# A change to a kernel

A Trainium2 kernel in raw Bass. Each change is traced through the code before it is run; then its result is given, and at the end why.

## The inputs

From the reference program:

~~~python
kernel_name = 'mk_dlrm_tower_d1_rec_r8_107fd1'
~~~

The reference program's inputs, by name, type and shape:

~~~text
dense_ctx: float32 [2048, 16]
ids: int32 [2048, 39]
tbl_0: float32 [125000, 64]
tbl_1: float32 [1250, 64]
tbl_2: float32 [1000, 64]
tbl_3: float32 [1000, 64]
tbl_4: float32 [1000, 64]
tbl_5: float32 [1000, 64]
tbl_6: float32 [1250, 64]
tbl_7: float32 [1250, 64]
tbl_8: float32 [1250, 64]
tbl_9: float32 [1000, 64]
tbl_10: float32 [1000, 64]
tbl_11: float32 [1250, 64]
tbl_12: float32 [1000, 64]
tbl_13: float32 [125000, 64]
tbl_14: float32 [12500, 64]
tbl_15: float32 [1250, 64]
tbl_16: float32 [1250, 64]
tbl_17: float32 [12500, 64]
tbl_18: float32 [125000, 64]
tbl_19: float32 [1000, 64]
tbl_20: float32 [1250, 64]
tbl_21: float32 [1000, 64]
tbl_22: float32 [12500, 64]
tbl_23: float32 [12500, 64]
tbl_24: float32 [1250, 64]
tbl_25: float32 [1250, 64]
tbl_26: float32 [1000, 64]
tbl_27: float32 [1250, 64]
tbl_28: float32 [1250, 64]
tbl_29: float32 [1250, 64]
tbl_30: float32 [1250, 64]
tbl_31: float32 [1250, 64]
tbl_32: float32 [12500, 64]
tbl_33: float32 [1250, 64]
tbl_34: float32 [1000, 64]
tbl_35: float32 [1250, 64]
tbl_36: float32 [1000, 64]
tbl_37: float32 [12500, 64]
tbl_38: float32 [12500, 64]
W_top1: float32 [144, 512]
b_top1: float32 [512]
W_top2: float32 [512, 256]
b_top2: float32 [256]
W_top3: float32 [256, 1]
L0_rec_inner_w: float32 [128, 39]
~~~

## The kernel

This version passes the check below.

~~~python
from contextlib import ExitStack
import concourse.bass as bass
import numpy as np
from concourse import mybir
F32 = mybir.dt.float32
BF16 = mybir.dt.bfloat16
F16 = mybir.dt.float16
F32R = mybir.dt.float32r
I32 = mybir.dt.int32
ALU = mybir.AluOpType
ACT = mybir.ActivationFunctionType
AX = mybir.AxisListType
P = 128
B, F, E, U = 2048, 39, 64, 128
D, H1, H2 = 16, 512, 256
TB = 128
NB = 2 * TB
STEPS = B // NB
KP = 125
PAIR_CH = [8] * 6 + [10]
PAIRS = len(PAIR_CH)
N_ONEHOT = 2 * PAIRS
MAX_CH = max(PAIR_CH)
PARTS = 3
J = 3
EG = 22
PITCH = J * EG
KT = J * F
UNITS = EG // 2
ORDER = [(g // 2, g % 2, j) for g in range(EG) for j in range(J) if g + EG * j < E]
QUADS = len(ORDER) // 4
FIRST_OF_UNIT = [min(n for n, o in enumerate(ORDER) if o[0] == u) for u in range(UNITS)] + [E]
XR = 4
SQ = 3
OHR = 3
STAGES = 4
HALVES = (slice(0, 4), slice(4, N_ONEHOT))
JOBS = [
    ("look", (0, 0), -0.9), ("look", (0, 1), -0.8), ("mlp", 0, 3), ("look", (1, 0), 3.5),
    ("look", (1, 1), 4.5), ("mlp", 1, 6.5), ("look", (2, 0), 7), ("look", (2, 1), 7),
    ("mlp", 2, 9.5), ("look", (3, 0), 10), ("look", (3, 1), 10.5), ("mlp", 3, 11.5),
    ("look", (4, 0), 12), ("look", (4, 1), 12.5), ("look", (5, 0), 13.5), ("look", (5, 1), 13.5),
    ("look", (6, 0), 15.5), ("look", (6, 1), 17),
]
assert len(JOBS) % 2 == 0
START = -4
TURN_AT = [-1.2, -1.2] + [2 * u - 4.3 for u in range(2, UNITS)]
TURN_LAG = 0.2
HIGH_LAG = -0.1
LOW_LAG = 0.5
QUAD_AT = [2 * ORDER[4 * q + 3][0] + ORDER[4 * q + 3][1] for q in range(QUADS)]
SQUARE_LAG = 0.1
ADD_LAG = 0.6
JOB_LAG = 0.4
FILL_LAG = 0.6
READ_LAG = -0.2
HOT_LEAD = 2.7
HOT_AT = [at - HOT_LEAD for kind, what, at in JOBS if kind == "look" and what[1] == 0]
CAST_AT = max(HOT_AT) + 1
def mlp_jobs(s):
    for n, (kind, part, at) in enumerate(JOBS):
        if kind == "mlp":
            yield n, max(at, EG - 0.6) if part >= 2 and isinstance(s, int) and s == STEPS - 1 else at
def last_in_ring(n, ring, slot):
    return max(m for m in range(n) if m % ring == slot)
def timetable(rows, s):
    steps = [(at + k * EG, k, name, n) for k in (-1, 0, 1) for at, name, n in rows(s + k)
             if START <= at + k * EG < START + EG]
    return [step[1:] for step in sorted(steps, key=lambda step: step[0])]
LOOKS = 2 * PAIRS
MLP_READS = [2, 4, 6, 7]
MLPS = MLP_READS[-1]
def build(nc, tables, ids, ids_by_field, dense_t, w_t, w1, b1, w2, b2, w3, out):
    with ExitStack() as ctx:
        def sb(name, shape, dt):
            return ctx.enter_context(nc.sbuf_tensor(name, shape, dt))
        def pb(name, shape, dt):
            return ctx.enter_context(nc.psum_tensor(name, shape, dt))
        def sem(name):
            return ctx.enter_context(nc.semaphore(name))
        x_all = sb("x_all", [P, 4, F * PITCH], F32)
        x = [x_all[:, k, :] for k in range(4)]
        x_slots = [t.rearrange("p (f c) -> p f c", c=PITCH) for t in x]
        stage = [x_all[0:KP, 2:4, :].rearrange("p k c -> p (k c)")[:, k * 2 * MAX_CH * E:][:, 0:2 * ch * E]
                 .rearrange("p (q c e) -> p q c e", q=2, c=ch)
                 for k, ch in [(n % STAGES, ch) for n, ch in enumerate(PAIR_CH)]]
        idx = [sb(f"idx{k}", [P, F], I32) for k in range(4)]
        idb = sb("idb", [KP, N_ONEHOT, NB], I32)
        idh = sb("idh", [KP, N_ONEHOT, NB], F16)
        onehot = [sb(f"onehot{k}", [KP, MAX_CH, 2, NB], BF16) for k in range(OHR)]
        table = [sb(f"table{k}", [KP, 2, ch, PARTS, E], BF16) for k, ch in enumerate(PAIR_CH)]
        row_no = {ch: sb(f"row_no{ch}", [KP, ch], F32) for ch in sorted(set(PAIR_CH))}
        xh = sb("xh", [KT, XR, 2, NB], F32R)
        xl = sb("xl", [KT, XR, 2, NB], F32R)
        wj = [sb(f"wj{j}", [KT, U], F32) for j in range(J)]
        wjh = [sb(f"wjh{j}", [KT, U], F32R) for j in range(J)]
        wjl = [sb(f"wjl{j}", [KT, U], F32R) for j in range(J)]
        ident = sb("ident", [P, P], F32)
        ones = sb("ones", [P, P], F32)
        sq = [sb(f"sq{k}", [P, 4 * NB], F32) for k in range(SQ)]
        acc_all = sb("acc_all", [P, 2, 4 * NB], F32)
        acc = [acc_all[:, k, :] for k in range(2)]
        z = [sb(f"z{k}", [P, NB], F32) for k in range(2)]
        dense = sb("dense", [P, B], F32R)
        dense_f = acc_all[0:D, :, :].rearrange("p k c -> p (k c)")
        y = [sb(f"y{k}", [1, NB], F32) for k in range(2)]
        w1z = sb("w1z", [P, H1], F32)
        w1d = sb("w1d", [P, H1], F32R)
        w2s = sb("w2s", [P, H1 // P, H2], F32)
        w3s = sb("w3s", [P, H2 // P], F32)
        b1s = sb("b1s", [P, H1 // P], F32)
        b2s = sb("b2s", [P, H2 // P], F32)
        h1 = sb("h1", [P, H1 // P, NB], F32)
        w1d_f = h1[0:D, 0:2, :].rearrange("p k c -> p (k c)")
        h2 = sb("h2", [P, H2 // P, NB], F32)
        delta = [pb(f"delta{k}", [P, 4 * NB], F32) for k in range(2)]
        turned = [pb(f"turned{k}", [P, 2, 2, TB], F32) for k in range(2)]
        side = [pb(f"side{k}", [P, 512], F32) for k in range(2)]
        idx_in = [sem(f"idx_in{k}") for k in range(4)]
        gathered = [sem(f"gathered{k}") for k in range(4)]
        idb_in = [sem(f"idb_in{half}") for half in range(2)]
        tables_in = [sem(f"tables_in{k}") for k in range(PAIRS)]
        wj_in = sem("wj_in")
        mlp_in = sem("mlp_in")
        rest_in = sem("rest_in")
        stored = [sem(f"stored{k}") for k in range(2)]
        pads_zero = sem("pads_zero")
        ones_set = sem("ones_set")
        wj_zero = sem("wj_zero")
        dense_zero = sem("dense_zero")
        ident_set = sem("ident_set")
        rows_set = sem("rows_set")
        part1 = sem("part1")
        rest1 = sem("rest1")
        part2 = sem("part2")
        split = sem("split")
        cast = sem("cast")
        hot = sem("hot")
        looked = sem("looked")
        filled = sem("filled")
        turned_up = sem("turned_up")
        xh_ready = sem("xh_ready")
        xl_ready = sem("xl_ready")
        dense_high = sem("dense_high")
        dense_low = sem("dense_low")
        wj_high = sem("wj_high")
        wj_low = sem("wj_low")
        projected = sem("projected")
        squared = sem("squared")
        summed = sem("summed")
        z_ready = sem("z_ready")
        mlp_done = sem("mlp_done")
        mlp_read = sem("mlp_read")
        out_row = out.rearrange("b o -> o b")
        at_units = lambda s: s * UNITS
        at_quads = lambda s: s * QUADS
        at_sums = lambda s: s * (QUADS - 1)
        at_looks = lambda s: (s + 1) * LOOKS
        at_pairs = lambda s: (s + 1) * PAIRS
        at_mlps = lambda s: (s - 1) * 4
        at_reads = lambda s: (s - 1) * MLPS
        def in_range(s, first=0, last=STEPS - 1):
            return not isinstance(s, int) or first <= s <= last
        def wait(eng, semaphore, value):
            if not isinstance(value, int) or value > 0:
                eng.wait_ge(semaphore, value)
        def supersteps(eng, step, first, last):
            assert (last - first) % 2 == 1
            with eng.Fori(0, (last - first + 1) // 2) as i:
                for k in range(2):
                    step(i * 2 + (first + k), (first + k) % 2)
        with nc.Block() as block:
            @block.sync
            def _(sp):
                def load_idx(s, k):
                    sp.dma_start(idx[k][:, :], ids[bass.ds((s * 2 + k % 2) * TB, TB), :]).then_inc(idx_in[k], 16)
                def load_idb(s):
                    for half, fields in enumerate(HALVES):
                        src = ids_by_field[fields, bass.ds(s * NB, NB)]
                        sp.dma_start(idb[:, fields, :], src.partition_broadcast(KP)).then_inc(idb_in[half], 16)
                load_idx(0, 0)
                load_idx(0, 1)
                load_idb(0)
                for k, ch in enumerate(PAIR_CH):
                    if k >= STAGES:
                        sp.wait_ge(split, k - STAGES + 1)
                    for q in range(2):
                        sp.dma_start(stage[k][:, q, :, :], tables[2 * k + q].rearrange("(p c) e -> p c e", c=ch)).then_inc(tables_in[k], 16)
                    if k == STAGES - 1:
                        sp.dma_start(dense_f[:, :], dense_t).then_inc(mlp_in, 16)
                        sp.dma_start(w1d_f[:, :], w1[P:P + D, :]).then_inc(mlp_in, 16)
                        sp.wait_ge(wj_zero, J)
                        for j in range(J):
                            sp.dma_start(wj[j][j:KT:J, :], w_t).then_inc(wj_in, 16)
                load_idx(1, 2)
                load_idx(1, 3)
                sp.wait_ge(cast, 2)
                load_idb(1)
                sp.dma_start(w1z[:, :], w1[0:P, :]).then_inc(rest_in, 16)
                sp.dma_start(w2s[:, :, :], w2.rearrange("(k p) n -> p k n", p=P)).then_inc(rest_in, 16)
                with nc.allow_non_contiguous_dma(reason="small vectors, once"):
                    sp.dma_start(w3s[:, :], w3.rearrange("(k p) o -> p (k o)", p=P)).then_inc(rest_in, 16)
                    sp.dma_start(b1s[:, :], b1.rearrange("(k p) -> p k", p=P)).then_inc(stored[0], 16)
                    sp.dma_start(b2s[:, :], b2.rearrange("(k p) -> p k", p=P)).then_inc(stored[1], 16)
                def step(s, p):
                    for k in (2 * p, 2 * p + 1):
                        sp.wait_ge(gathered[k], (s - p) * (8 * (F - N_ONEHOT)))
                        load_idx(s, k)
                    sp.wait_ge(cast, s * 2)
                    load_idb(s)
                supersteps(sp, step, 2, STEPS - 1)
                sp.wait_ge(cast, STEPS * 2)
                load_idb(STEPS - 1)
                for k in range(2):
                    sp.wait_ge(stored[k], 16 + 16 * (STEPS // 2))
            @block.gpsimd
            def _(pool):
                def gather(s, p, first=False):
                    if not first:
                        pool.wait_ge(turned_up, at_units(s - 1))
                    for k in (2 * p, 2 * p + 1):
                        pool.wait_ge(idx_in[k], 16 if first else s * 8 + (16 - 8 * p))
                        if not first:
                            pool.nop(nofuse=True)
                        for f in range(N_ONEHOT, F):
                            pool.indirect_dma_start(
                                x_slots[k][:, f, 0:E], None, tables[f],
                                bass.IndirectOffsetOnAxis(idx[k][:, f:f + 1], 0),
                            ).then_inc(gathered[k], 16)
                for ch, rows in row_no.items():
                    pool.iota(rows[:, :], [[1, ch]], base=0, channel_multiplier=ch,
                              allow_small_or_imprecise_dtypes=True).then_inc(rows_set, 1)
                pool.wait_ge(ones_set, 1)
                pool.affine_select(ident[:, :], ones[:, :], [[-1, P]], ALU.is_equal, 0.0,
                                   base=0, channel_multiplier=1).then_inc(ident_set, 1)
                gather(0, 0, first=True)
                pool.wait_ge(split, PAIRS)
                gather(1, 1, first=True)
                supersteps(pool, gather, 2, STEPS - 1)
            @block.tensor
            def _(pe):
                def free_bank(s, n):
                    known = isinstance(s, int)
                    for back in range(3):
                        for m in reversed(range(n if back == 0 else len(JOBS))):
                            kind, what = JOBS[m][:2]
                            there = not known or (s - back >= 1 if kind == "mlp" else -1 <= s - back < STEPS - 1)
                            if m % 2 == n % 2 and there:
                                if kind == "look":
                                    pe.wait_ge(filled, at_looks(s - back) + 2 * what[0] + what[1] + 1)
                                else:
                                    pe.wait_ge(mlp_read, at_reads(s - back) + MLP_READS[what])
                                return
                def look_up(s, n, k, h):
                    free_bank(s, n)
                    if h == 0:
                        pe.wait_ge(hot, at_pairs(s) + k + 1)
                    if isinstance(s, int) and s == -1 and h == 0:
                        pe.wait_ge(split, k + 1)
                    for q in range(2):
                        for c in range(PAIR_CH[k]):
                            mm = pe.matmul(side[n % 2][:, q * PARTS * E:(q + 1) * PARTS * E],
                                           onehot[k % OHR][:, c, q, h * TB:(h + 1) * TB],
                                           table[k][:, q, c, :, :].rearrange("p r e -> p (r e)"),
                                           start=c == 0, stop=c == PAIR_CH[k] - 1)
                    mm.then_inc(looked, 1)
                def mlp(s, n, part, p):
                    if part == 0:
                        pe.wait_ge(z_ready, s)
                    free_bank(s, n)
                    bank = side[n % 2]
                    if part < 2:
                        for m in range(2):
                            cols = slice((2 * part + m) * P, (2 * part + m + 1) * P)
                            o = bank[:, m * NB:(m + 1) * NB]
                            pe.matmul(o, w1z[:, cols], z[1 - p][:, :], start=True, stop=False)
                            mm = pe.matmul(o, w1d[:, cols], dense[:, bass.ds((s - 1) * NB, NB)],
                                           start=False, stop=True)
                    elif part == 2:
                        for m in range(2):
                            for k in range(H1 // P):
                                if m == 0:
                                    pe.wait_ge(mlp_read, at_reads(s) + k + 1)
                                mm = pe.matmul(bank[:, m * NB:(m + 1) * NB], w2s[:, k, m * P:(m + 1) * P],
                                               h1[:, k, :], start=k == 0, stop=k == H1 // P - 1)
                    else:
                        for k in range(H2 // P):
                            pe.wait_ge(mlp_read, at_reads(s) + MLP_READS[1] + k + 1)
                            mm = pe.matmul(bank[0:1, 0:NB], w3s[:, k:k + 1], h2[:, k, :],
                                           start=k == 0, stop=k == H2 // P - 1)
                    mm.then_inc(mlp_done, 1)
                def transpose(s, u, p):
                    if u == 0:
                        for k in (2 * p, 2 * p + 1):
                            pe.wait_ge(gathered[k], (s - p + 2) * (8 * (F - N_ONEHOT)))
                        pe.wait_ge(filled, at_looks(s))
                    wait(pe, xl_ready, at_units(s) + (u - 1 if u >= 2 else 0))
                    for g in range(2):
                        for h in range(2):
                            e0 = 2 * u + g
                            mm = pe.transpose(turned[u % 2][0:KT, g, h, :], x[2 * p + h][:, e0:e0 + EG * (KT - 1) + 1:EG],
                                              ident[:, :])
                    mm.then_inc(turned_up, 1)
                def project(s, group):
                    u, g = group // 2, group % 2
                    if g == 0:
                        pe.wait_ge(xl_ready, at_units(s) + u + 1)
                    for n in range(len(ORDER)):
                        if ORDER[n][:2] != (u, g):
                            continue
                        j = ORDER[n][2]
                        quad = n // 4
                        if n % 4 == 0:
                            wait(pe, squared, at_quads(s) + quad - 1)
                        o = delta[quad % 2][:, (n % 4) * NB:(n % 4 + 1) * NB]
                        pe.matmul(o, wjh[j][:, :], xh[:, u % XR, g, :], start=True, stop=False)
                        pe.matmul(o, wjh[j][:, :], xl[:, u % XR, g, :], start=False, stop=False)
                        mm = pe.matmul(o, wjl[j][:, :], xh[:, u % XR, g, :], start=False, stop=True)
                        if n % 4 == 3:
                            mm.then_inc(projected, 1)
                def rows(s):
                    todo = []
                    if in_range(s):
                        todo += [(TURN_AT[u] + TURN_LAG, "transpose", u) for u in range(UNITS)]
                        todo += [(g, "project", g) for g in range(EG)]
                    if in_range(s, last=STEPS - 2):
                        todo += [(at + JOB_LAG, "look up", n) for n, (kind, _, at) in enumerate(JOBS) if kind == "look"]
                    if in_range(s, first=1, last=STEPS):
                        todo += [(at + JOB_LAG, "mlp", n) for n, at in mlp_jobs(s)]
                    return todo
                def step(s, p):
                    for k, name, n in timetable(rows, s):
                        if name == "transpose":
                            transpose(s + k, n, (p + k) % 2)
                        elif name == "project":
                            project(s + k, n)
                        elif name == "look up":
                            look_up(s + k, n, *JOBS[n][1])
                        else:
                            mlp(s + k, n, JOBS[n][1], (p + k) % 2)
                pe.wait_ge(ident_set, 1)
                for n, (kind, what, _) in enumerate(JOBS):
                    if kind == "look":
                        look_up(-1, n, *what)
                pe.wait_ge(pads_zero, 2)
                pe.wait_ge(wj_low, J)
                step(-1, 1)
                step(0, 0)
                pe.wait_ge(pads_zero, 4)
                pe.wait_ge(dense_low, 4)
                pe.wait_ge(rest_in, 16 * 3)
                supersteps(pe, step, 1, STEPS - 2)
                step(STEPS - 1, 1)
                step(STEPS, 0)
            @block.scalar
            def _(act):
                def cast_ids(s, half):
                    fields = HALVES[half]
                    act.wait_ge(idb_in[half], s * 16 + 16)
                    if half == 0:
                        wait(act, hot, at_pairs(s - 1))
                    act.activation(idh[:, fields, :], idb[:, fields, :], ACT.Copy).then_inc(cast, 1)
                def free_xr(s, u):
                    last = u - XR if u >= XR else last_in_ring(UNITS, XR, u % XR)
                    wait(act, projected, at_quads(s if u >= XR else s - 1) + (FIRST_OF_UNIT[last + 1] - 1) // 4 + 1)
                def high_half(s, u):
                    act.wait_ge(turned_up, at_units(s) + u + 1)
                    free_xr(s, u)
                    act.activation(xh[:, u % XR, :, :], turned[u % 2][0:KT, :, :, :].rearrange("p g h b -> p g (h b)"),
                                   ACT.Copy).then_inc(xh_ready, 1)
                def square(s, quad, p):
                    act.wait_ge(projected, at_quads(s) + quad + 1)
                    if quad == 0:
                        to = acc[p]
                    else:
                        wait(act, summed, at_sums(s) + quad - 1 - (SQ - 1))
                        to = sq[(quad - 1) % SQ]
                    act.activation(to[:, :], delta[quad % 2][:, :], ACT.Square).then_inc(squared, 1)
                def read_mlp(s, n, part, p):
                    act.wait_ge(mlp_done, at_mlps(s) + part + 1)
                    bank = side[n % 2]
                    if part < 3:
                        to, bias = ((h1, b1s), (h1, b1s), (h2, b2s))[part]
                        for m in range(2):
                            k = 2 * part + m if part < 2 else m
                            act.activation(to[:, k, :], bank[:, m * NB:(m + 1) * NB], ACT.Relu,
                                           bias=bias[:, k:k + 1]).then_inc(mlp_read, 1)
                    else:
                        act.wait_ge(stored[1 - p], s * 8 + 8 * p)
                        act.activation(y[1 - p][:, :], bank[0:1, 0:NB], ACT.Copy).then_inc(mlp_read, 1)
                        act.wait_ge(mlp_read, at_reads(s) + MLPS)
                        act.dma_start(out_row[:, bass.ds((s - 1) * NB, NB)], y[1 - p][:, :]).then_inc(stored[1 - p], 16)
                def rows(s):
                    todo = []
                    if in_range(s):
                        todo += [(TURN_AT[u] + HIGH_LAG, "high half", u) for u in range(UNITS)]
                        todo += [(QUAD_AT[q] + SQUARE_LAG, "square", q) for q in range(QUADS)]
                    if in_range(s, first=1, last=STEPS):
                        todo += [(at + JOB_LAG + READ_LAG, "read mlp", n) for n, at in mlp_jobs(s)]
                    if in_range(s, last=STEPS - 2):
                        todo += [(CAST_AT + 0.1 * half, "cast ids", half) for half in range(2)]
                    return todo
                def step(s, p):
                    for k, name, n in timetable(rows, s):
                        if name == "high half":
                            high_half(s + k, n)
                        elif name == "square":
                            square(s + k, n, (p + k) % 2)
                        elif name == "read mlp":
                            read_mlp(s + k, n, JOBS[n][1], (p + k) % 2)
                        else:
                            cast_ids(s + k + 2, n)
                cast_ids(0, 0)
                cast_ids(0, 1)
                for k in range(PAIRS + 1):
                    if k < PAIRS:
                        act.wait_ge(tables_in[k], 32)
                        act.activation(table[k][:, :, :, 0, :], stage[k], ACT.Copy).then_inc(part1, 1)
                    if k:
                        act.wait_ge(rest1, k)
                        act.activation(table[k - 1][:, :, :, 1, :], stage[k - 1], ACT.Copy).then_inc(part2, 1)
                    if k == STAGES - 1:
                        act.wait_ge(wj_in, 16 * J)
                        for j in range(J):
                            act.activation(wjh[j][:, :], wj[j][:, :], ACT.Copy).then_inc(wj_high, 1)
                        act.wait_ge(mlp_in, 32)
                        act.wait_ge(dense_zero, 2)
                        act.activation(dense[0:D, :], dense_f[:, :], ACT.Copy).then_inc(dense_high, 1)
                        act.activation(dense[64:64 + D, :], dense_f[:, :], ACT.Copy).then_inc(dense_high, 1)
                        act.activation(w1d[0:D, :], w1d_f[:, :], ACT.Copy).then_inc(dense_high, 1)
                        act.activation(w1d[32:32 + D, :], w1d_f[:, :], ACT.Copy).then_inc(dense_high, 1)
                act.wait_ge(dense_low, 2)
                act.activation(dense[96:96 + D, :], dense[32:32 + D, :].bitcast(F32), ACT.Copy).then_inc(dense_low, 1)
                act.activation(w1d[96:96 + D, :], w1d[64:64 + D, :].bitcast(F32), ACT.Copy).then_inc(dense_low, 1)
                cast_ids(1, 0)
                cast_ids(1, 1)
                step(-1, 1)
                step(0, 0)
                for k in range(2):
                    act.wait_ge(stored[k], 16)
                supersteps(act, step, 1, STEPS - 2)
                step(STEPS - 1, 1)
                step(STEPS, 0)
            @block.vector
            def _(dve):
                def make_hot(s, k):
                    dve.wait_ge(cast, (s + 1) * 2 + (1 if 2 * k + 2 <= HALVES[0].stop else 2))
                    if k >= OHR:
                        dve.wait_ge(looked, at_looks(s) + 2 * (k - OHR) + 2)
                    elif not (isinstance(s, int) and s == -1):
                        dve.wait_ge(looked, at_looks(s - 1) + 2 * last_in_ring(PAIRS, OHR, k) + 2)
                    ch = PAIR_CH[k]
                    for c in range(ch):
                        ins = dve.tensor_scalar(onehot[k % OHR][:, c, :, :], idh[:, 2 * k:2 * k + 2, :],
                                                row_no[ch][:, c:c + 1], None, ALU.is_equal)
                    ins.then_inc(hot, 1)
                def low_half(s, u):
                    dve.wait_ge(xh_ready, at_units(s) + u + 1)
                    dve.tensor_tensor(xl[:, u % XR, :, :], turned[u % 2][0:KT, :, :, :].rearrange("p g h b -> p g (h b)"),
                                      xh[:, u % XR, :, :].bitcast(F32), ALU.subtract).then_inc(xl_ready, 1)
                def fill(s, n, k, h, p):
                    dve.wait_ge(looked, at_looks(s) + 2 * k + h + 1)
                    parts = side[n % 2][:, 0:2 * PARTS * E].rearrange("p (q r e) -> p q e r", q=2, r=PARTS)
                    dve.tensor_reduce(x_slots[2 * p + h][:, 2 * k:2 * k + 2, 0:E], parts, AX.X, ALU.add).then_inc(filled, 1)
                def add(s, quad, p):
                    if quad == 0:
                        return
                    dve.wait_ge(squared, at_quads(s) + quad + 1)
                    if quad > 1:
                        dve.wait_ge(summed, at_sums(s) + quad - 1)
                    dve.tensor_tensor(acc[p][:, :], acc[p][:, :], sq[(quad - 1) % SQ][:, :], ALU.add).then_inc(summed, 1)
                    if quad == QUADS - 1:
                        dve.wait_ge(summed, at_sums(s) + quad)
                        dve.tensor_reduce(z[p][:, :], acc[p][:, :].rearrange("p (e b) -> p b e", e=4), AX.X,
                                          ALU.add).then_inc(z_ready, 1)
                def rows(s):
                    todo = []
                    if in_range(s):
                        todo += [(TURN_AT[u] + LOW_LAG, "low half", u) for u in range(UNITS)]
                        todo += [(QUAD_AT[q] + ADD_LAG, "add", q) for q in range(QUADS)]
                    if in_range(s, last=STEPS - 2):
                        todo += [(at + FILL_LAG, "fill", n) for n, (kind, _, at) in enumerate(JOBS) if kind == "look"]
                        todo += [(HOT_AT[k], "make hot", k) for k in range(PAIRS)]
                    return todo
                def step(s, p):
                    for k, name, n in timetable(rows, s):
                        if name == "low half":
                            low_half(s + k, n)
                        elif name == "add":
                            add(s + k, n, (p + k) % 2)
                        elif name == "fill":
                            fill(s + k, n, *JOBS[n][1], (p + k + 1) % 2)
                        else:
                            make_hot(s + k, n)
                dve.memset(ones[:, :], 1.0).then_inc(ones_set, 1)
                for j in range(J):
                    dve.memset(wj[j][:, :], 0.0).then_inc(wj_zero, 1)
                for t in x_slots[0:2]:
                    dve.memset(t[:, :, E:PITCH], 0.0).then_inc(pads_zero, 1)
                dve.memset(w1d[:, :].bitcast(F32), 0.0).then_inc(dense_zero, 1)
                dve.memset(dense[:, :].bitcast(F32), 0.0).then_inc(dense_zero, 1)
                dve.wait_ge(rows_set, len(row_no))
                make_hot(-1, 0)
                make_hot(-1, 1)
                def fill_first(pair):
                    for n, (kind, what, _) in enumerate(JOBS):
                        if kind == "look" and what[0] == pair:
                            fill(-1, n, *what, 0)
                for k in range(PAIRS + 1):
                    if k < PAIRS:
                        dve.wait_ge(part1, k + 1)
                        dve.tensor_tensor(stage[k], stage[k], table[k][:, :, :, 0, :], ALU.subtract).then_inc(rest1, 1)
                    if k:
                        dve.wait_ge(part2, k)
                        dve.tensor_tensor(table[k - 1][:, :, :, 2, :], stage[k - 1], table[k - 1][:, :, :, 1, :],
                                          ALU.subtract).then_inc(split, 1)
                    if k == PAIRS - 2:
                        dve.wait_ge(wj_high, J)
                        for j in range(J):
                            dve.tensor_tensor(wjl[j][:, :], wj[j][:, :], wjh[j][:, :].bitcast(F32), ALU.subtract).then_inc(wj_low, 1)
                        dve.wait_ge(dense_high, 4)
                        dve.tensor_tensor(dense[32:32 + D, :], dense_f[:, :], dense[0:D, :].bitcast(F32), ALU.subtract).then_inc(dense_low, 1)
                        dve.tensor_tensor(w1d[64:64 + D, :], w1d_f[:, :], w1d[0:D, :].bitcast(F32), ALU.subtract).then_inc(dense_low, 1)
                    if k >= 2:
                        fill_first(k - 2)
                        if k < PAIRS:
                            make_hot(-1, k)
                fill_first(PAIRS - 1)
                dve.wait_ge(split, PAIRS)
                for t in x_slots[2:4]:
                    dve.memset(t[:, :, E:PITCH], 0.0).then_inc(pads_zero, 1)
                step(-1, 1)
                step(0, 0)
                supersteps(dve, step, 1, STEPS - 2)
                step(STEPS - 1, 1)
                step(STEPS, 0)
def kernel(**inputs):
    import concourse.bacc as bacc
    from concourse.bass_utils import run_bass_kernel_spmd as run
    nc = bacc.Bacc("TRN2", target_bir_lowering=False, num_devices=1)
    arrays = {}
    def put(name, a):
        a = np.ascontiguousarray(a)
        arrays[name] = a
        return nc.dram_tensor(name, a.shape, mybir.dt.from_np(a.dtype), kind="ExternalInput").ap()
    small = []
    for ch in PAIR_CH:
        small += [f for f in range(F) if inputs[f"tbl_{f}"].shape[0] == KP * ch and f not in small][:2]
    slots = small + [f for f in range(F) if f not in small]
    ids = np.asarray(inputs["ids"])
    tables = [put(f"tbl_{f}", inputs[f"tbl_{f}"]) for f in slots]
    args = [
        put("ids", ids[:, slots]),
        put("ids_by_field", ids[:, small].T),
        put("dense_t", np.asarray(inputs["dense_ctx"]).T),
        put("w_t", np.asarray(inputs["L0_rec_inner_w"])[:, slots].T),
    ]
    args += [put(n, inputs[n]) for n in ("W_top1", "b_top1", "W_top2", "b_top2", "W_top3")]
    out = nc.dram_tensor("out", (B, 1), F32, kind="ExternalOutput").ap()
    build(nc, tables, *args, out)
    r = run(nc, [arrays], core_ids=[0])
    return r.results[0]["out"]
~~~

## The check

Each version is built for the chip and then run in the instruction-level simulator with its race detector on. The run must end, and the outputs must be finite and agree with the reference within bounds. A version can fail by a data race, a semaphore race, a deadlock, NaN or inf, wrong values, a read of memory that it has not written, or a refusal by the build. The simulator fills memory that was never written with NaN and refuses most reads of bytes that still belong to an earlier tile.

## Change 1, to the kernel above

~~~diff
--- before.py
+++ after.py
@@ -27,12 +27,14 @@
 PITCH = J * EG
 KT = J * F
 UNITS = EG // 2
-ORDER = [(g // 2, g % 2, j) for g in range(EG) for j in range(J) if g + EG * j < E]
-QUADS = len(ORDER) // 4
-FIRST_OF_UNIT = [min(n for n, o in enumerate(ORDER) if o[0] == u) for u in range(UNITS)] + [E]
+ORDER = [(u, j) for u in range(UNITS) for j in range(J) if 2 * u + 1 + EG * j < E]
+QUADS = len(ORDER) // 2
+FIRST_OF_UNIT = [min(n for n, o in enumerate(ORDER) if o[0] == u) for u in range(UNITS)] + [E // 2]
 XR = 4
-SQ = 3
-OHR = 3
+XS = 3
+MOVES = 3 * J
+SQ = 2
+OHR = 2
 STAGES = 4
 HALVES = (slice(0, 4), slice(4, N_ONEHOT))
 JOBS = [
@@ -43,12 +45,14 @@
     ("look", (6, 0), 15.5), ("look", (6, 1), 17),
 ]
 assert len(JOBS) % 2 == 0
-START = -4
-TURN_AT = [-1.2, -1.2] + [2 * u - 4.3 for u in range(2, UNITS)]
+LEAD = 5.2
+START = -6
+TURN_AT = [2 * u - LEAD for u in range(UNITS)]
 TURN_LAG = 0.2
 HIGH_LAG = -0.1
 LOW_LAG = 0.5
-QUAD_AT = [2 * ORDER[4 * q + 3][0] + ORDER[4 * q + 3][1] for q in range(QUADS)]
+PAIR_AT = [2 * u + 0.6 * j for u, j in ORDER]
+QUAD_AT = [PAIR_AT[2 * q + 1] + 0.6 for q in range(QUADS)]
 SQUARE_LAG = 0.1
 ADD_LAG = 0.6
 JOB_LAG = 0.4
@@ -92,9 +96,10 @@
         row_no = {ch: sb(f"row_no{ch}", [KP, ch], F32) for ch in sorted(set(PAIR_CH))}
         xh = sb("xh", [KT, XR, 2, NB], F32R)
         xl = sb("xl", [KT, XR, 2, NB], F32R)
-        wj = [sb(f"wj{j}", [KT, U], F32) for j in range(J)]
-        wjh = [sb(f"wjh{j}", [KT, U], F32R) for j in range(J)]
-        wjl = [sb(f"wjl{j}", [KT, U], F32R) for j in range(J)]
+        xs = [sb(f"xs{k}", [3 * F, J, 2, NB], F32R) for k in range(XS)]
+        w3t = sb("w3t", [3 * F, U], F32)
+        wh3 = sb("wh3", [3 * F, U], F32R)
+        ws = sb("ws", [3 * F, U], F32R)
         ident = sb("ident", [P, P], F32)
         ones = sb("ones", [P, P], F32)
         sq = [sb(f"sq{k}", [P, 4 * NB], F32) for k in range(SQ)]
@@ -126,7 +131,6 @@
         stored = [sem(f"stored{k}") for k in range(2)]
         pads_zero = sem("pads_zero")
         ones_set = sem("ones_set")
-        wj_zero = sem("wj_zero")
         dense_zero = sem("dense_zero")
         ident_set = sem("ident_set")
         rows_set = sem("rows_set")
@@ -143,8 +147,10 @@
         xl_ready = sem("xl_ready")
         dense_high = sem("dense_high")
         dense_low = sem("dense_low")
-        wj_high = sem("wj_high")
-        wj_low = sem("wj_low")
+        stacked = [sem(f"stacked{k}") for k in range(XS)]
+        w_high = sem("w_high")
+        w_low = sem("w_low")
+        w_ready = sem("w_ready")
         projected = sem("projected")
         squared = sem("squared")
         summed = sem("summed")
@@ -159,6 +165,9 @@
         at_pairs = lambda s: (s + 1) * PAIRS
         at_mlps = lambda s: (s - 1) * 4
         at_reads = lambda s: (s - 1) * MLPS
+        def at_stack(s, u):
+            uses = len(range(u % XS, UNITS, XS))
+            return (s * uses + u // XS + 1) * (16 * MOVES)
         def in_range(s, first=0, last=STEPS - 1):
             return not isinstance(s, int) or first <= s <= last
         def wait(eng, semaphore, value):
@@ -189,9 +198,8 @@
                     if k == STAGES - 1:
                         sp.dma_start(dense_f[:, :], dense_t).then_inc(mlp_in, 16)
                         sp.dma_start(w1d_f[:, :], w1[P:P + D, :]).then_inc(mlp_in, 16)
-                        sp.wait_ge(wj_zero, J)
-                        for j in range(J):
-                            sp.dma_start(wj[j][j:KT:J, :], w_t).then_inc(wj_in, 16)
+                        for c in range(3):
+                            sp.dma_start(w3t[c * F:(c + 1) * F, :], w_t).then_inc(wj_in, 16)
                 load_idx(1, 2)
                 load_idx(1, 3)
                 sp.wait_ge(cast, 2)
@@ -202,15 +210,31 @@
                     sp.dma_start(w3s[:, :], w3.rearrange("(k p) o -> p (k o)", p=P)).then_inc(rest_in, 16)
                     sp.dma_start(b1s[:, :], b1.rearrange("(k p) -> p k", p=P)).then_inc(stored[0], 16)
                     sp.dma_start(b2s[:, :], b2.rearrange("(k p) -> p k", p=P)).then_inc(stored[1], 16)
-                def step(s, p):
-                    for k in (2 * p, 2 * p + 1):
-                        sp.wait_ge(gathered[k], (s - p) * (8 * (F - N_ONEHOT)))
-                        load_idx(s, k)
-                    sp.wait_ge(cast, s * 2)
-                    load_idb(s)
-                supersteps(sp, step, 2, STEPS - 1)
-                sp.wait_ge(cast, STEPS * 2)
-                load_idb(STEPS - 1)
+                def restack(s, u):
+                    if u >= XS or not (isinstance(s, int) and s == 0):
+                        last = u - XS if u >= XS else last_in_ring(UNITS, XS, u % XS)
+                        sp.wait_ge(projected, at_quads(s if u >= XS else s - 1) + (FIRST_OF_UNIT[last + 1] - 1) // 2 + 1)
+                    to = xs[u % XS]
+                    for ready, half, copies in ((xh_ready, xh, (0, 2)), (xl_ready, xl, (1,))):
+                        sp.wait_ge(ready, at_units(s) + u + 1)
+                        for c in copies:
+                            for j in range(J):
+                                sp.dma_start(to[c * F:(c + 1) * F, j, :, :].bitcast(F32),
+                                             half[j:KT:J, u % XR, :, :].bitcast(F32)).then_inc(stacked[u % XS], 16)
+                def step(s, p, ids_too=True):
+                    for u in range(UNITS):
+                        restack(s, u)
+                        if u == 1 and ids_too:
+                            for k in (2 * p, 2 * p + 1):
+                                sp.wait_ge(gathered[k], (s - p + 2) * (8 * (F - N_ONEHOT)))
+                                load_idx(s + 2, k)
+                            sp.wait_ge(cast, s * 2 + 4)
+                            load_idb(s + 2)
+                step(0, 0)
+                supersteps(sp, step, 1, STEPS - 4)
+                step(STEPS - 3, 1)
+                step(STEPS - 2, 0, False)
+                step(STEPS - 1, 1, False)
                 for k in range(2):
                     sp.wait_ge(stored[k], 16 + 16 * (STEPS // 2))
             @block.gpsimd
@@ -301,28 +325,22 @@
                             mm = pe.transpose(turned[u % 2][0:KT, g, h, :], x[2 * p + h][:, e0:e0 + EG * (KT - 1) + 1:EG],
                                               ident[:, :])
                     mm.then_inc(turned_up, 1)
-                def project(s, group):
-                    u, g = group // 2, group % 2
-                    if g == 0:
-                        pe.wait_ge(xl_ready, at_units(s) + u + 1)
-                    for n in range(len(ORDER)):
-                        if ORDER[n][:2] != (u, g):
-                            continue
-                        j = ORDER[n][2]
-                        quad = n // 4
-                        if n % 4 == 0:
-                            wait(pe, squared, at_quads(s) + quad - 1)
-                        o = delta[quad % 2][:, (n % 4) * NB:(n % 4 + 1) * NB]
-                        pe.matmul(o, wjh[j][:, :], xh[:, u % XR, g, :], start=True, stop=False)
-                        pe.matmul(o, wjh[j][:, :], xl[:, u % XR, g, :], start=False, stop=False)
-                        mm = pe.matmul(o, wjl[j][:, :], xh[:, u % XR, g, :], start=False, stop=True)
-                        if n % 4 == 3:
-                            mm.then_inc(projected, 1)
+                def project(s, n):
+                    u, j = ORDER[n]
+                    if j == 0:
+                        pe.wait_ge(stacked[u % XS], at_stack(s, u))
+                    quad = n // 2
+                    if n % 2 == 0:
+                        wait(pe, squared, at_quads(s) + quad - 1)
+                    mm = pe.matmul(delta[quad % 2][:, (n % 2) * 2 * NB:(n % 2 + 1) * 2 * NB], ws[:, :],
+                                   xs[u % XS][:, j, :, :].rearrange("p g b -> p (g b)"), start=True, stop=True)
+                    if n % 2 == 1:
+                        mm.then_inc(projected, 1)
                 def rows(s):
                     todo = []
                     if in_range(s):
                         todo += [(TURN_AT[u] + TURN_LAG, "transpose", u) for u in range(UNITS)]
-                        todo += [(g, "project", g) for g in range(EG)]
+                        todo += [(PAIR_AT[n], "project", n) for n in range(len(ORDER))]
                     if in_range(s, last=STEPS - 2):
                         todo += [(at + JOB_LAG, "look up", n) for n, (kind, _, at) in enumerate(JOBS) if kind == "look"]
                     if in_range(s, first=1, last=STEPS):
@@ -343,7 +361,7 @@
                     if kind == "look":
                         look_up(-1, n, *what)
                 pe.wait_ge(pads_zero, 2)
-                pe.wait_ge(wj_low, J)
+                pe.wait_ge(w_ready, 2)
                 step(-1, 1)
                 step(0, 0)
                 pe.wait_ge(pads_zero, 4)
@@ -361,8 +379,10 @@
                         wait(act, hot, at_pairs(s - 1))
                     act.activation(idh[:, fields, :], idb[:, fields, :], ACT.Copy).then_inc(cast, 1)
                 def free_xr(s, u):
+                    if isinstance(s, int) and s == 0 and u < XR:
+                        return
                     last = u - XR if u >= XR else last_in_ring(UNITS, XR, u % XR)
-                    wait(act, projected, at_quads(s if u >= XR else s - 1) + (FIRST_OF_UNIT[last + 1] - 1) // 4 + 1)
+                    act.wait_ge(stacked[last % XS], at_stack(s if u >= XR else s - 1, last))
                 def high_half(s, u):
                     act.wait_ge(turned_up, at_units(s) + u + 1)
                     free_xr(s, u)
@@ -420,15 +440,17 @@
                         act.wait_ge(rest1, k)
                         act.activation(table[k - 1][:, :, :, 1, :], stage[k - 1], ACT.Copy).then_inc(part2, 1)
                     if k == STAGES - 1:
-                        act.wait_ge(wj_in, 16 * J)
-                        for j in range(J):
-                            act.activation(wjh[j][:, :], wj[j][:, :], ACT.Copy).then_inc(wj_high, 1)
+                        act.wait_ge(wj_in, 16 * 3)
+                        act.activation(wh3[:, :], w3t[:, :], ACT.Copy).then_inc(w_high, 1)
+                        act.activation(ws[0:64, :], w3t[0:64, :], ACT.Copy).then_inc(w_ready, 1)
                         act.wait_ge(mlp_in, 32)
                         act.wait_ge(dense_zero, 2)
                         act.activation(dense[0:D, :], dense_f[:, :], ACT.Copy).then_inc(dense_high, 1)
                         act.activation(dense[64:64 + D, :], dense_f[:, :], ACT.Copy).then_inc(dense_high, 1)
                         act.activation(w1d[0:D, :], w1d_f[:, :], ACT.Copy).then_inc(dense_high, 1)
                         act.activation(w1d[32:32 + D, :], w1d_f[:, :], ACT.Copy).then_inc(dense_high, 1)
+                act.wait_ge(w_low, 1)
+                act.activation(ws[64:2 * F, :], w3t[64:2 * F, :], ACT.Copy).then_inc(w_ready, 1)
                 act.wait_ge(dense_low, 2)
                 act.activation(dense[96:96 + D, :], dense[32:32 + D, :].bitcast(F32), ACT.Copy).then_inc(dense_low, 1)
                 act.activation(w1d[96:96 + D, :], w1d[64:64 + D, :].bitcast(F32), ACT.Copy).then_inc(dense_low, 1)
@@ -493,8 +515,6 @@
                         else:
                             make_hot(s + k, n)
                 dve.memset(ones[:, :], 1.0).then_inc(ones_set, 1)
-                for j in range(J):
-                    dve.memset(wj[j][:, :], 0.0).then_inc(wj_zero, 1)
                 for t in x_slots[0:2]:
                     dve.memset(t[:, :, E:PITCH], 0.0).then_inc(pads_zero, 1)
                 dve.memset(w1d[:, :].bitcast(F32), 0.0).then_inc(dense_zero, 1)
@@ -515,9 +535,8 @@
                         dve.tensor_tensor(table[k - 1][:, :, :, 2, :], stage[k - 1], table[k - 1][:, :, :, 1, :],
                                           ALU.subtract).then_inc(split, 1)
                     if k == PAIRS - 2:
-                        dve.wait_ge(wj_high, J)
-                        for j in range(J):
-                            dve.tensor_tensor(wjl[j][:, :], wj[j][:, :], wjh[j][:, :].bitcast(F32), ALU.subtract).then_inc(wj_low, 1)
+                        dve.wait_ge(w_high, 1)
+                        dve.tensor_tensor(ws[64:3 * F, :], w3t[64:3 * F, :], wh3[64:3 * F, :].bitcast(F32), ALU.subtract).then_inc(w_low, 1)
                         dve.wait_ge(dense_high, 4)
                         dve.tensor_tensor(dense[32:32 + D, :], dense_f[:, :], dense[0:D, :].bitcast(F32), ALU.subtract).then_inc(dense_low, 1)
                         dve.tensor_tensor(w1d[64:64 + D, :], w1d_f[:, :], w1d[0:D, :].bitcast(F32), ALU.subtract).then_inc(dense_low, 1)
~~~

### Trace

1. Hunks in order.
- Constants: `ORDER` becomes (u, j) pairs, `QUADS = len(ORDER) // 2`, `XS = 3`, `MOVES = 9`, `SQ = 2`, `OHR = 2`, `START = -6`, new `TURN_AT`, `PAIR_AT`, `QUAD_AT`.
- SBUF: `wj/wjh/wjl` replaced by `xs[0..2]` [117, 3, 2, 256] F32R, `w3t`, `wh3`, `ws`.
- Semaphores: `wj_zero`, `wj_high`, `wj_low` go; `stacked[0..2]`, `w_high`, `w_low`, `w_ready` come; `at_stack` added.
- SP: three loads of `w_t` into `w3t`; `restack` copies `xh`/`xl` to `xs`; id loads move inside the new `step`; the final `load_idb(STEPS - 1)` is removed.
- PE: `project` is one matmul per pair, 512 columns of `delta`; waits on `stacked`, `w_ready`.
- ACT: `free_xr` waits on `stacked`; copies to `wh3`, `ws[0:64]`, `ws[64:78]`.
- DVE: `wj` memsets removed; subtract into `ws[64:117]`.

2. Counts. `2u+1+22j < 64` drops only (10, 2): 32 pairs, `QUADS` = 16, as before. `FIRST_OF_UNIT` = 0, 3, …, 30, 32. Columns covered: e = 2u+g+22j, for j=2 and u ≤ 9 up to 63. All 64 are projected once.

3. Space. New: `xs` 3 × 6144 = 18432 bytes. Freed: one `onehot` 10240, one `sq` 4096, six weight tiles 3072, total 17408. Growth is 1024 bytes, so no sum is formed.

4. Weights. `ws[0:64]` high from ACT, `ws[64:117]` low from DVE after `w_high`, then `ws[64:78]` overwritten with high after `act.wait_ge(w_low, 1)`. Rows 0..77 high, 78..116 low, against `xs` blocks xh, xl, xh: the same three products. `w_ready` has exactly two increments and PE waits for 2; the second follows `w_low`, so the DVE write is covered. Engine operands start at partition 0 or 64, both DVE inputs at 64. The matmul output is 512 fp32, one bank.

5. Restack DMA. `half[j:KT:J, ...]` steps partitions in dim 0 as a DMA source, 39 rows of 2 KiB, bitcast F32 on both sides, so no cast on the SP queue. Whether the builder accepts a bitcast write into an F32R matmul operand by DMA, the Trainium skill does not say.

6. `stacked` values. Slot 0 holds u = 0, 3, 6, 9 (4 uses), slot 1 u = 1, 4, 7, 10 (4), slot 2 u = 2, 5, 8 (3); each use adds 144. Can the wait at 144 be met by mixed uses? Restack u=3 waits `projected` ≥ (3−1)//2+1 = 2, pair 3, which follows the PE wait for unit 0's full 144. u=4: (6−1)//2+1 = 3, pair 5. Across steps, u=0 has last = 9: (30−1)//2+1 = 15; u=1 has last = 10: 16; u=2 has last = 8: 14. Each reuse follows the last read. `free_xr(s,4)` waits 144 on slot 0; restack of u=3 is not ordered behind that ACT wait except through `xh_ready` ≥ 4, issued earlier; a later passing of a threshold is still only after unit 0 completed. `free_xr(s,1)` has last = 9, `free_xr(s,3)` last = 7, matching the ring of 4.

7. Window. `START = -6`: the earliest row is `TURN_AT[0] + HIGH_LAG` = −5.3; latest rows: `QUAD_AT[15]` = 20.6+0.6 = 21.2, add at 21.8, last mlp 21.8. Windows −6..16 relative to s, with k=−1 covering 16..38: every row is emitted once.

8. PE order against restack. Transpose u at 2u−5.0, project pairs of u at 2u, 2u+0.6, 2u+1.2. Restack u needs pair 3(u−2) for u=3 (pair 3, time 2.0), u=4 pair 5 (3.2), u=5 pair 9 (time 6.0), all before 2u. SP is in order, restack 3 blocks until time 2; project of pair 3 needs restack 1, earlier. High half of u=4 at 2.7 on ACT needs restack 0; fine. High half u=7 at 8.7 needs restack 3. Transpose u waits `xl_ready` u−1 (unit u−2). Transpose(s,0) at −5.0 needs `filled` ≥ `at_looks(s)`, all looks of step s−1; the last look of s−1 is at 17.4, that is −4.6 relative to s.

9. That ordering is the suspicion. In PE program order, transpose(s,0) at s-time −5.0 = 17.0 of step s−1. `look_up(s-1, 17)` with at=17 stands at 17 + `JOB_LAG` = 17.4. `transpose` with u == 0 does `pe.wait_ge(filled, at_looks(s))`. `at_looks(s)` = (s+1)·14. Looks of step −1 give `filled` 1..14 (`at_looks(-1)` = 0). Looks of step s−1 give s·14+1 .. (s+1)·14. So transpose(s,0) needs all 14 fills of step s−1, including (6,1). In the passing code `TURN_AT[0]` = −1.2, time 21.0, after 17.4.

10. Running it. For s=0: `step(-1)` contains rows(0) with k=1 and at+22 < 16, so at < −6: none. Correction to the mapping: window is START ≤ at+22k < 16. In `step(0)`, k=0 rows with at in −6..16, k=−1 rows(−1) with at ≥ 16. On PE rows(−1): `in_range(-1)` is false for all groups, since first is 0 or 1. So step 0 runs transpose(0,0) with `filled` ≥ 14, met by `fill_first`. The first loop trip is `step(1)`, with symbolic s: k=−1 brings rows(0) with at ≥ 16: look n=17 at 17.4−22 = −4.6 (look n=16 at 15.9 ran in step 0). k=0 brings transpose(1,0) at −5.2+0.2 = −5.0. Sorted by time, transpose(1,0) comes first.

11. There PE executes `pe.wait_ge(filled, at_looks(1))` = 28. Fills so far: 14 from step −1 and 13 from step 0, total 27. The 28th is `fill(0, 17, 6, 1)`, which waits `looked` ≥ 14+12+1+1 = 28. `looked` is incremented only by PE matmuls in `look_up`, and the 28th look-up stands behind the wait on the PE queue. PE waits for DVE, DVE for PE. The wait can never be met on any schedule.

12. Does anything stop earlier? `OHR = 2` in the prologue: `make_hot(-1,k)` for k ≥ 2 waits `looked` ≥ 2(k−2)+2, looks of pair k−2, whose fills come just before through `fill_first(k-2)`; look of pair k−2 needs `split` k−1, done. In step 0, `make_hot(0,2)` at 7−2.7 = 4.3 waits `looked` ≥ 14+2, done at −0.4. `make_hot(0,3)` at 7.3 needs look (1,1) at 4.9. `make_hot(0,4)` at 9.3 needs (2,1) at 7.4. `make_hot(0,5)` at 10.8 needs (3,1) at 10.9 on PE, which needs bank 1 freed by fill n=7 at 7.6; met. `make_hot(0,6)` at 12.8 needs (4,1), freed by fill n=10 at 11.1. `make_hot(0,0)` at −3.6 needs pair 6 of step −1.

13. SP in step 0: after restack 1 it waits `cast` ≥ 4, from the prologue casts, and `gathered` for step 0; met. `SQ = 2`: square q waits `summed` ≥ q−2, the add of quad q−2, the reader of the same `sq` slot. `load_idb(2)` follows `cast` 4, so `idb` is free. ACT's `w_low` wait follows its table loop, and DVE increments it at k=5. None of these blocks or races in step 0.

14. Weighing. The cycle of step 11 is certain on every schedule, at the start of step 1. A build refusal over the strided or F32R DMA is possible but rests on nothing printed; a semaphore complaint on `stacked` was closed in step 6. The forecast is a deadlock.

Verdict before the run: it deadlocks (chance of passing: 3 in 100).

### Result

The version deadlocked.

~~~text
DeadlockException: Deadlock detected!
simulate(): machine quiescent with 6 timeline(s) still parked — deadlock:
  Core 0: PE waits for DVE, DVE waits for ACT, ACT waits for PE.
  The program has branches, so an instruction said to be still to come may never run.
  Core 0: PE is stuck at I-5439 (FusedRegOps, just before kernel.py:325): filled (Sem134) is 27 and must be >= 28. DVE I-4718 (TensorReduce, kernel.py:486) adds 1 on each pass of its loop, and DVE is stuck in that loop at I-4735; 29 more instructions would add to it.
  Core 0: DVE is stuck at I-4735 (TensorTensor, kernel.py:481): xh_ready (Sem136) is 11 and must be >= 12. ACT I-3811 (Activation, kernel.py:389) would add 1, but comes 1 instruction after I-5465, where ACT is stuck; 32 more instructions would add to it.
  Core 0: ACT is stuck at I-5465 (FusedRegOps, just before kernel.py:389): turned_up (Sem135) is 11 and must be >= 12. PE I-2364 (Matmult, kernel.py:325) would add 1, but comes 4 instructions after I-5439, where PE is stuck; 32 more instructions would add to it.
  Core 0: PL is stuck at I-5435 (FusedRegOps, just before kernel.py:250): turned_up (Sem135) is 11 and must be >= 22. PE I-2364 (Matmult, kernel.py:325) would add 1, but comes 4 instructions after I-5439, where PE is stuck; 32 more instructions would add to it.
  Core 0: SP is stuck at I-5417 (FusedRegOps, just before kernel.py:222): projected (Sem146) is 13 and must be >= 15. PE I-2346 (Matmult, kernel.py:335) adds 1 on each pass of its loop, and PE is stuck in that loop at I-5439; 51 more instructions would add to it.
~~~

## Trying a fix

Step 11 found it: PE holds at `filled` 27 of 28. DVE has the same inversion, held at `xh_ready` 11 of 12 by `low_half` (-4.7) before `fill` (-4.4). `LEAD` must be under 4.8. Two hidden faults: `sq` reuse across steps, and the dropped ninth `load_idb`.

~~~diff
--- before.py
+++ after.py
@@ -46,5 +46,5 @@
 ]
 assert len(JOBS) % 2 == 0
-LEAD = 5.2
+LEAD = 4.7
 START = -6
 TURN_AT = [2 * u - LEAD for u in range(UNITS)]
@@ -231,4 +231,7 @@
                             sp.wait_ge(cast, s * 2 + 4)
                             load_idb(s + 2)
+                        elif u == 1 and s == STEPS - 2:
+                            sp.wait_ge(cast, STEPS * 2)
+                            load_idb(STEPS - 1)
                 step(0, 0)
                 supersteps(sp, step, 1, STEPS - 4)
@@ -394,5 +397,5 @@
                         to = acc[p]
                     else:
-                        wait(act, summed, at_sums(s) + quad - 1 - (SQ - 1))
+                        wait(act, summed, at_sums(s) + max(quad - 1 - (SQ - 1), 0))
                         to = sq[(quad - 1) % SQ]
                     act.activation(to[:, :], delta[quad % 2][:, :], ACT.Square).then_inc(squared, 1)
~~~

Look-up 17 (-4.6) now precedes transpose 0 (-4.5), and its fill (-4.4) precedes `low_half` (-4.2). Fifteen sums over two `sq` slots give quads 15 and 1 one slot, so square 1 now waits for all sums of the step before. `cast_ids(8)` needs `idb_in` 144; the restored load supplies it after 16 casts, without blocking later restacks. The risk is an unseen ordering fault among the moved rows; space is unchanged. A pass is likely. Chance of passing: 84 in 100.

The patched version passed the check.

The run confirms that the three edits together end the deadlock; the version was not run on a chip, and no run tested an edit alone. `LEAD` cures the fault by order, and the added load and wait follow from the code's counts. The new `LEAD` puts every transpose 0.5 later in the timetable, a quarter of the 2 that it allots to one unit. "`LEAD` must be under 4.8" holds only with the other rows fixed: moving `("look", (6, 1), 17)` earlier is another place.

## Why change 1 failed

The rule comes from the code: a wait must not precede, on its own queue, any work that must run before its count can be reached, directly or through other engines. Before the change, `TURN_AT[0]` = -1.2 kept unit 0's transpose behind the last look-up of the step before. A chip would hang too (not run): the wait stands ahead of the only matmuls that lead to the missing increment.

The trace in hindsight. Steps 9 to 11 decided it. Step 11 has DVE held at the fill; the message shows it held earlier, at `low_half`, waiting on ACT.

Step 12 names two wrong fills. Look (3,1) is job n=10 and uses bank 0; in step 0, `free_bank` skips the mlp job n=8 and waits for fill n=6 at 7.6, not for fill n=7 on bank 1. Look (4,1) is job n=13 and uses bank 1; it waits for fill n=9 at 10.6, not for fill n=10 at 11.1. Both waits are met, so the conclusion of the step stands.

The trace did not follow two further hunks beyond step 0, and the failing run stopped before them. `cast_ids(8, ...)` waits for a ninth `load_idb`, and the failing version issues eight. The slot check of step 13 holds within one step, but with `SQ = 2` the `square` of quad 1 waits only for the add of quad 14 while quad 15 of the step before still uses `sq[0]`. The patched version restores the load in step `STEPS - 2` and raises that wait with `max(..., 0)`; neither bears on the reported deadlock.

The doubt of step 5 is settled for the build: the strided F32R restack DMA was accepted.

To carry over. When a change moves a job earlier in a software-pipelined timetable, recompute its position against the previous step's late jobs on the same engine queue. Check that nothing its waits depend on, directly or through other engines, stands behind it on its own queue.
